# A change to a kernel

A Trainium2 kernel in raw Bass. Each change is traced through the code before it is run; then its result is given, and at the end why.

## The inputs

From the reference program:

~~~python
kernel_name = 'mk_gps_d1_gnn_r64_7f28a4'
~~~

The reference program's inputs, by name, type and shape:

~~~text
x: float32 [10000, 512]
src: int32 [12500]
dst: int32 [12500]
L0_gnn_W1: float32 [512, 1024]
L0_gnn_a_src1: float32 [4, 256]
L0_gnn_a_dst1: float32 [4, 256]
L0_gnn_b1: float32 [1024]
L0_gnn_W2: float32 [1024, 1024]
L0_gnn_a_src2: float32 [4, 256]
L0_gnn_a_dst2: float32 [4, 256]
L0_gnn_b2: float32 [1024]
L0_gnn_Wfc: float32 [1024, 512]
L0_gnn_bfc: float32 [512]
L0_mix_qkv_w: float32 [1536, 512]
L0_mix_qkv_b: float32 [1536]
L0_mix_out_w: float32 [512, 512]
L0_mix_out_b: float32 [512]
L0_mix_ln_gamma: float32 [512]
L0_mix_ln_beta: float32 [512]
L0_ffn_Wr: float32 [512, 8]
L0_ffn_br: float32 [8]
L0_ffn_W1: float32 [8, 512, 32]
L0_ffn_b1: float32 [8, 32]
L0_ffn_W2: float32 [8, 32, 512]
L0_ffn_b2: float32 [8, 512]
~~~

## The kernel

This version passes the check below. Parts that the changes do not touch are left out, as marked.

~~~python
import concourse.bass as bass
from concourse import mybir
from contextlib import ExitStack
f32 = mybir.dt.float32
f32r = mybir.dt.float32r
bf16 = mybir.dt.bfloat16
i32 = mybir.dt.int32
ALU = mybir.AluOpType
ACT = mybir.ActivationFunctionType
AX = mybir.AxisListType
P = 128
N = 10000
D = 512
HC = 1024
HEADS = 4
C = HC // HEADS
NT = -(-N // P)
LAST = N - (NT - 1) * P
NPAD = NT * P
HALF = 2 * C + 2 * HEADS
ALS, ALD = 2 * C, 2 * C + HEADS
ALS2, DEN = HALF + 2 * C, HALF + 2 * C + HEADS
ROW = 2 * HALF
# ... lines 24 to 26 left out
EP, EK = 125, 100
SLOTS = 64
NITEMS = -(-(NT + (EP * EK) // SLOTS + 4) // 4) * 4
IG = NITEMS // 4
PADSLOT = 16384 * 256 + 255
NEG = -1.0e30
# ... lines 33 to 39 left out
assert NITEMS % 4 == 0 and IG <= P
def head_at(h):
    return h * C if h < 2 else HALF + (h - 2) * C
def chunk_at(k):
    return k * P if k < 4 else HALF + (k - 4) * P
# ... lines 45 to 51 left out
    def mark(self, ins):
        ins.then_inc(self.sem, 1)
        self.n += 1
    def sync(self):
        self.eng.wait_ge(self.sem, self.base + self.n)
    def link(self, ins):
        self.mark(ins)
        self.sync()
def semaphores(nc, stack, suffix=""):
# ... lines 61 to 64 left out
    def sem(name):
        taken.append(nc.alloc_semaphore(name + suffix))
# ... lines 67 to 69 left out
def wait_apart(e, sem, value, carrier):
    e.wait_ge(sem, value)
    e.sem_inc(carrier, 1)
def build(nc, x, src, dst, W1, as1, ad1, b1, W2, as2, ad2, b2, Wfc, bfc, qkv_w, qkv_b, out_w, out_b,
# ... lines 74 to 77 left out
    slots = nc.dram_tensor("slot_table", (NITEMS * SLOTS, 1), i32)
    keep = ExitStack()
    with keep:
        def ksb(name, shape, dt=f32):
            return keep.enter_context(nc.sbuf_tensor(name, shape, dt))
        K = {}
        K["ident"] = ksb("ident", [P, P])
# ... lines 85 to 88 left out
        K["items"] = ksb("items", [1, 2 * NITEMS], i32)
        K["nitems"] = ksb("nitems", [1, 2], i32)
        K["iota"] = ksb("iota_node", [P, P])
        K["slot_src"] = ksb("slot_src", [2 * SLOTS, NITEMS], i32)
        K["slot_dst"] = ksb("slot_dst", [2 * SLOTS, NITEMS])
# ... lines 94 to 110 left out
def edges(nc, K, pre, src, dst, dram):
    with ExitStack() as st:
        def sb(name, shape, dt=f32):
            return st.enter_context(nc.sbuf_tensor(name, shape, dt))
# ... lines 115 to 122 left out
        iop = K["iota"]
        oh = sb("edge_in_tile", [EP, NT, EK], bf16)
        ol = sb("loop_in_tile", [EP, NT, EK], bf16)
        on = sb("at_node", [EP, EK, P], bf16)
        rk = sb("rank", [P, NT, EK])
        low = sb("earlier", [P, P], bf16)
        one = sb("ones_b", [P, P], bf16)
# ... lines 130 to 137 left out
        row = sb("item_row", [1, NITEMS])
        first = sb("item_first", [1, NITEMS])
        par = sb("item_parity", [1, NITEMS])
        offl = sb("item_base", [1, NITEMS])
        nn = sb("n_items_f", [1, 2])
        ni = sb("n_items_i", [1, 2], i32)
        pad = sb("pad_slots", [P, NITEMS * SLOTS // P], i32)
        zr = sb("zero_row", [P, NT])
        psa = [st.enter_context(nc.psum_tensor(f"ps_rank{i}", [P, 5 * EK], f32)) for i in range(2)]
        psb = [st.enter_context(nc.psum_tensor(f"ps_total{i}", [P, 5 * EK], f32)) for i in range(2)]
        psl = st.enter_context(nc.psum_tensor("ps_loops", [P, NT], f32))
        psi = st.enter_context(nc.psum_tensor("ps_items", [1, NITEMS], f32))
# ... lines 150 to 156 left out
        def _(e):
# ... lines 158 to 160 left out
            for h in range(2):
                e.dma_start(pre["w1"][:, :, h * HALF:h * HALF + 2 * C],
                            pre["src"]["w1"][:, h * 2 * C:(h + 1) * 2 * C].rearrange("(k p) n -> p k n", p=P)).then_inc(pre["loaded"], 16)
            for j, a in enumerate(pre["src"]["att"]):
                e.dma_start(pre["att"][:, j, :], a.rearrange("(o h) c -> o (h c)", o=1).to_broadcast([P, HC])).then_inc(pre["loaded"], 16)
# ... lines 166 to 170 left out
        def _(e):
            pc = Chain(e, pool)
            e.memset(pad[:, :], PADSLOT).then_inc(pads, 1)
            pc.mark(e.memset(K["ident"][:, :], 0.0))
# ... lines 175 to 179 left out
            pc.mark(e.affine_select(out=K["ident"][:, :], in_=K["ident"][:, :], compare_op=ALU.not_equal,
                                    fill=1.0, base=0, pattern=[[-1, P]], channel_multiplier=1))
            pc.mark(e.affine_select(out=K["incl"][:, :], in_=K["incl"][:, :], compare_op=ALU.is_gt,
                                    fill=0.0, base=0, pattern=[[1, P]], channel_multiplier=-1))
            pc.mark(e.affine_select(out=low[:, :], in_=low[:, :], compare_op=ALU.is_gt,
# ... lines 185 to 188 left out
            pc.mark(e.iota(iot[:, :], pattern=[[1, NT]], base=0, channel_multiplier=0,
                           allow_small_or_imprecise_dtypes=True))
            pc.mark(e.iota(iop[:, :], pattern=[[1, P]], base=0, channel_multiplier=0,
                           allow_small_or_imprecise_dtypes=True))
            pc.mark(e.iota(itp[:, :], pattern=[[IG, 4]], base=0, channel_multiplier=1,
                           allow_small_or_imprecise_dtypes=True))
            pc.mark(e.iota(par[:, :].rearrange("p (a b) -> p a b", b=2), pattern=[[0, NITEMS // 2], [1, 2]],
# ... lines 196 to 199 left out
        def _(e):
# ... lines 201 to 218 left out
            e.tensor_tensor(oh[:, :, :], iot[0:EP, :].unsqueeze(2).to_broadcast([EP, NT, EK]),
                            te[:, :].unsqueeze(1).to_broadcast([EP, NT, EK]), ALU.is_equal).then_inc(onehots, 1)
            e.tensor_tensor(ol[:, :, :], iot[0:EP, :].unsqueeze(2).to_broadcast([EP, NT, EK]),
                            tl[:, :].unsqueeze(1).to_broadcast([EP, NT, EK]), ALU.is_equal).then_inc(onehots, 1)
            e.tensor_tensor(on[:, :, :], iop[0:EP, :].unsqueeze(1).to_broadcast([EP, EK, P]),
                            lf[:, :].unsqueeze(2).to_broadcast([EP, EK, P]), ALU.is_equal).then_inc(onehots, 1)
            for j, (a, b) in enumerate(chunks):
                w = (b - a) * EK
                e.wait_ge(mm_done, j + 1)
                c.link(e.tensor_tensor_scan(rk[:, a:b, :].rearrange("p a b -> p (a b)"),
                                            wrap[:, 0:b - a, :].rearrange("p a b -> p (a b)"),
                                            psb[j % 2][:, 0:w], 0.0, ALU.mult, ALU.add))
# ... lines 231 to 235 left out
            c.link(e.tensor_scalar(cnt[:, :], cnt[:, :], float(SLOTS - 1), None, ALU.add))
# ... lines 237 to 242 left out
            c.link(e.tensor_scalar(base[:, :], base[:, :], float(SLOTS), None, ALU.mult))
            c.link(e.tensor_tensor(rk[0:EP, :, :], rk[0:EP, :, :],
                                   base[0:EP, :].unsqueeze(2).to_broadcast([EP, NT, EK]), ALU.add))
            c.link(e.tensor_tensor(rk[0:EP, :, :], rk[0:EP, :, :], oh[:, :, :], ALU.mult))
            c.link(e.tensor_reduce(pf[:, :], rk[0:EP, :, :].rearrange("p t k -> p k t"), axis=AX.X, op=ALU.add))
# ... lines 248 to 250 left out
            for g in range(4):
                c.link(e.tensor_scalar(cmp_[:, :], end[:, :], itp[:, g:g + 1], None, ALU.is_le))
                c.link(e.reduce_sum(tlt[:, g:g + 1], cmp_[:, :], axis=AX.X))
# ... lines 254 to 256 left out
            c.mark(e.tensor_copy(K["items"][:, 0:NITEMS], row[:, :]))
            c.link(e.memset(first[:, :], 1.0))
            c.link(e.tensor_tensor(first[:, 1:NITEMS], row[:, 1:NITEMS], row[:, 0:NITEMS - 1], ALU.not_equal))
# ... lines 260 to 263 left out
            c.link(e.tensor_copy(K["items"][:, NITEMS:2 * NITEMS], offl[:, :]))
# ... lines 265 to 270 left out
        def _(e):
            e.wait_ge(consts, 1)
            e.wait_ge(onehots, 1)
            for j, (a, b) in enumerate(chunks):
# ... lines 275 to 278 left out
                e.matmul(psb[j % 2][:, 0:w], one[0:EP, :], m, start=True, stop=True)
# ... lines 280 to 285 left out
            for g in range(4):
                last = e.matmul(psi[:, g * IG:(g + 1) * IG], tlt[0:IG, g:g + 1], K["ident"][0:IG, 0:IG],
                                start=True, stop=True)
            last.then_inc(items_row, 1)
def dense_in(nc, K, pre, wq, x, qkv_b, gamma, beta, dram):
    with ExitStack() as st:
        def sb(name, shape, dt=f32):
            return st.enter_context(nc.sbuf_tensor(name, shape, dt))
# ... lines 294 to 299 left out
def weights_in(nc, K, pre, st, w1, wkv, bkv, wq, qkv_b, gamma, beta):
    def sb(name, shape, dt=f32):
        return st.enter_context(nc.sbuf_tensor(name, shape, dt))
# ... lines 303 to 310 left out
    psb = [st.enter_context(nc.psum_tensor(f"ps_wb{i}", [P, D], f32)) for i in range(2)]
# ... lines 312 to 320 left out
    def _(e):
        for t, s in ((gc, gamma), (bc, beta), (qb, qkv_b[0:D])):
            e.dma_start(t[:, :], s.rearrange("(k p) -> p k", p=P), allow_slow_non_contiguous=True).then_inc(small_in, 16)
        e.dma_start(kvb[:, :], qkv_b[D:3 * D].rearrange("(o c) -> o c", o=1).to_broadcast([P, 2 * D])).then_inc(small_in, 16)
# ... lines 325 to 343 left out
    def _(e):
        for n, (b, k) in enumerate(BLOCKS):
            if n >= 2:
                e.wait_ge(taken, n - 1)
            for j in range(4):
                last = e.transpose(pst[n % 2][:, j * P:(j + 1) * P], qs[:, 4 * b + j, k * P:(k + 1) * P], K["ident"][:, :])
# ... lines 350 to 352 left out
        for b in range(2):
            for k in range(KD):
                e.matmul(psb[b][:, :], brep[:, k, :], raw[:, k, (b + 1) * D:(b + 2) * D], start=(k == 0), stop=(k == KD - 1))
# ... lines 356 to 360 left out
    def _(e):
        c = Chain(e, dv)
        for k in range(KD):
            c.link(e.tensor_tensor(paired(tmp[:, 1, k % 2, :]), halves(w1s[:, k, :]), paired(arep[:, 1, :]), ALU.mult))
            c.mark(e.reduce_sum(w1s[:, k, ALD:HALF], tmp[:, 1, k % 2, :].rearrange("p (h c) -> p h c", h=HEADS), axis=AX.X))
            e.wait_ge(pool_prod, k + 1)
            e.reduce_sum(w1s[:, k, ALS:ALD], tmp[:, 0, k % 2, :].rearrange("p (h c) -> p h c", h=HEADS), axis=AX.X).then_inc(folded, 1)
# ... lines 368 to 372 left out
        c.link(e.tensor_copy(w1s[:, :, ALS2:DEN], w1s[:, :, ALS:ALD]))
        for lo, hi in ((ALS, HALF), (ALS2, DEN)):
            c.mark(e.tensor_copy(w1[:, 0, :, lo:hi], w1s[:, :, lo:hi]))
        c.sync()
        for lo, hi in ((ALS, HALF), (ALS2, DEN)):
            c.mark(e.tensor_tensor(w1[:, 1, :, lo:hi], w1s[:, :, lo:hi], w1[:, 0, :, lo:hi].bitcast(f32), ALU.subtract))
        e.wait_ge(small_in, 64)
        e.tensor_copy(brep[:, :, :], bc[:, :].unsqueeze(2).to_broadcast([P, KD, P])).then_inc(rep_ready, 1)
# ... lines 381 to 385 left out
        for b in range(2):
            c.mark(e.tensor_tensor(bkv[:, b * D:(b + 1) * D], kvb[:, b * D:(b + 1) * D], psb[b][:, :], ALU.add))
        c.link(e.tensor_tensor(K["bq"][:, :], qb[:, :], psq[:, :], ALU.add))
def tiles_in(nc, K, st, w1, wkv, bkv, x, dram):
    def sb(name, shape, dt=f32):
        return st.enter_context(nc.sbuf_tensor(name, shape, dt))
# ... lines 392 to 410 left out
    names = ("var_ready roots_ready scales_ready xn_ready x_turned hi_ready lo_ready h_done h_taken den_ready "
             "k_done v_done k_taken v_taken kexp_ready kv_ready kvt_done kvt_taken x_free ho_free "
             "a_dve bn_seen slot_free slot_copied").split()
    S = {n: sem(n) for n in names}
# ... lines 415 to 419 left out
    def _(e):
        with e.Fori(0, TRIPS) as t:
            it = e.snap(t)
            for p in range(2):
                i = it * 2 + p
                e.wait_ge(S["xn_ready"], i + 1)
                e.dma_start(xb[:, p, :], x[bass.ds(i * P, P), :]).then_inc(x_in[p], 16)
# ... lines 427 to 430 left out
    def _(e):
        with e.Fori(0, EK // 2) as t:
            it = e.snap(t)
            for p in range(2):
                k = it * 2 + p
                e.tensor_copy(idx[:, p, 0:1], K["pos"][0:EP, bass.ds(k, 1)]).then_inc(S["slot_copied"], 1)
                e.tensor_copy(idx[:, p, 1:2], K["val"][0:EP, bass.ds(k, 1)]).then_inc(S["slot_copied"], 1)
                wait_apart(e, S["slot_copied"], k * 2 + 2, S["slot_free"])
                e.indirect_dma_start(out=dram["slots"].ap(), out_offset=bass.IndirectOffsetOnAxis(ap=idx[:, p, 0:1], axis=0),
                                     in_=idx[:, p, 1:2], in_offset=None, bounds_check=NITEMS * SLOTS - 1,
# ... lines 441 to 443 left out
    def _(e):
# ... lines 445 to 449 left out
        def normalise(i, p):
# ... lines 451 to 454 left out
            e.activation(xn[:, :], xb[:, p, :], ACT.Identity, bias=K["stat"][:, bass.ds(i, 1), 1],
                         scale=K["stat"][:, bass.ds(i, 1), 0]).then_inc(S["xn_ready"], 1)
# ... lines 457 to 460 left out
        def body(i, it, p, ahead=True):
# ... lines 462 to 465 left out
            q = K["stat"][:, bass.ds(i, 1), 2]
# ... lines 467 to 475 left out
            e.wait_ge(S["den_ready"], i + 1)
            e.dma_start(dram["h1t"].ap()[bass.ds(i * P, P), :], ho[:, p, :]).then_inc(h_out[p], 16)
# ... lines 478 to 487 left out
    def _(e):
        c = Chain(e, S["a_dve"])
        def stats(i, it, p):
# ... lines 491 to 499 left out
            s = K["stat"][:, bass.ds(i, 1), :]
            c.mark(e.tensor_copy(K["stat"][:, bass.ds(i, 1), 2], sq[:, 1:2]))
            c.link(e.reciprocal(K["stat"][:, bass.ds(i, 1), 0], sq[:, 0:1]))
            e.scalar_tensor_tensor(K["stat"][:, bass.ds(i, 1), 1], mv[:, 0:1], -1.0, K["stat"][:, bass.ds(i, 1), 0],
# ... lines 504 to 507 left out
        def body(i, it, p, ahead=True):
# ... lines 509 to 511 left out
            e.tensor_copy(ho[:, p, DEN:ROW], K["den0"][:, bass.ds(i, 1)].to_broadcast([P, HEADS])).then_inc(S["den_ready"], 1)
# ... lines 513 to 554 left out
    def _(e):
# ... lines 556 to 558 left out
        def turn(i):
            e.wait_ge(S["xn_ready"], i + 3)
            e.wait_ge(S["lo_ready"], i + 1)
            for k in range(KD):
                last = e.transpose(pst[:, k * P:(k + 1) * P], xn[:, k * P:(k + 1) * P], K["ident"][:, :])
# ... lines 564 to 571 left out
        def kv(n, p, rows=P):
            e.wait_ge(S["kv_ready"], n + 1)
            e.wait_ge(S["kvt_taken"], n + 1)
            for b in range(KD):
                o = (pskv0, pskv1)[b // 2][:, (b % 2) * (P + 1):(b % 2 + 1) * (P + 1)]
                last = e.matmul(o, kf[0:rows, p, b * P:(b + 1) * P], vf[0:rows, p, b, :], start=True, stop=True)
# ... lines 578 to 606 left out
def gat_weights(nc, K, st, layer, w, bcol, bias, W, att_s, att_d, dram):
    def sb(name, shape, dt=f32):
        return st.enter_context(nc.sbuf_tensor(f"{name}{layer}", shape, dt))
# ... lines 610 to 614 left out
    raw = sb("slots_raw", [IG, 4, SLOTS], i32)
    si, di = sb("slots_src_i", [IG, 4, SLOTS], i32), sb("slots_dst_i", [IG, 4, SLOTS], i32)
    sf = sb("slots_f", [IG, 2, 4, 2, SLOTS])
    ps = [st.enter_context(nc.psum_tensor(f"ps_slots{layer}{i}", [2 * SLOTS, NITEMS], f32)) for i in range(2)]
# ... lines 619 to 628 left out
    def _(e):
        if layer == 1:
            e.dma_start(raw[:, :, :], dram["slots"].ap().rearrange("(g i s) o -> i g (s o)", i=IG, s=SLOTS)).then_inc(s_in, 16)
            for j, a in enumerate((att_s, att_d)):
                e.dma_start(arep[:, j, :], a.rearrange("(o h) c -> o (h c)", o=1).to_broadcast([P, HC])).then_inc(a_in, 16)
# ... lines 634 to 641 left out
            e.activation(product_part(w[:, 0, k, :]), product_part(ws[:, k, :]), ACT.Copy).then_inc(w_hi, 1)
    def low(e, k):
        return e.tensor_tensor(product_part(w[:, 1, k, :]), product_part(ws[:, k, :]), product_part(w[:, 0, k, :]).bitcast(f32),
                               ALU.subtract)
    @block.gpsimd
    def _(e):
        if layer == 1:
            e.wait_ge(a_in, 32)
        for k in range(KH):
            if layer == 1:
                e.wait_ge(w_in[k], 16)
                if k >= 2:
                    e.wait_ge(folded, k - 1)
                e.tensor_tensor(paired(tmp[:, 0, k % 2, :]), halves(ws[:, k, :]), paired(arep[:, 0, :]), ALU.mult).then_inc(pool_prod, 1)
            if k % 2 == 0:
                e.wait_ge(w_hi, k + 1)
                low(e, k).then_inc(pool_lo, 1)
        e.wait_ge(pool_lo, KH // 2)
    @block.vector
    def _(e):
        c = Chain(e, dv)
        if layer == 1:
            e.wait_ge(s_in, 16)
            c.mark(e.tensor_scalar(si[:, :, :], raw[:, :, :], 8, None, ALU.arith_shift_right))
            c.mark(e.tensor_scalar(di[:, :, :], raw[:, :, :], 255, None, ALU.bitwise_and))
            c.sync()
            for h in range(2):
                c.mark(e.tensor_scalar(sf[:, 0, :, h, :], si[:, :, :], 2.0, float(h), ALU.mult, ALU.add))
                c.mark(e.tensor_copy(sf[:, 1, :, h, :], di[:, :, :]))
            c.sync()
            e.engine_nop().then_inc(parts, 1)
            e.wait_ge(turned, 1)
            c.mark(e.tensor_copy(K["slot_src"][:, :], ps[0][:, :]))
            c.mark(e.tensor_copy(K["slot_dst"][:, :], ps[1][:, :]))
            e.wait_ge(a_in, 32)
        for k in range(KH):
            if layer == 1:
                e.wait_ge(w_in[k], 16)
                c.link(e.tensor_tensor(paired(tmp[:, 1, k % 2, :]), halves(ws[:, k, :]), paired(arep[:, 1, :]), ALU.mult))
                c.mark(e.reduce_sum(ws[:, k, ALD:HALF], tmp[:, 1, k % 2, :].rearrange("p (h c) -> p h c", h=HEADS), axis=AX.X))
                e.wait_ge(pool_prod, k + 1)
                e.reduce_sum(ws[:, k, ALS:ALD], tmp[:, 0, k % 2, :].rearrange("p (h c) -> p h c", h=HEADS), axis=AX.X)\
                 .then_inc(folded, 1)
            if k % 2:
                e.wait_ge(w_hi, k + 1)
                c.mark(low(e, k))
        if layer == 1:
            e.wait_ge(folded, KH)
            c.sync()
            c.link(e.tensor_copy(ws[:, :, ALS2:DEN], ws[:, :, ALS:ALD]))
            for lo, hi in ((ALS, HALF), (ALS2, DEN)):
                c.mark(e.tensor_copy(w[:, 0, :, lo:hi], ws[:, :, lo:hi]))
            c.sync()
            for lo, hi in ((ALS, HALF), (ALS2, DEN)):
                c.mark(e.tensor_tensor(w[:, 1, :, lo:hi], ws[:, :, lo:hi], w[:, 0, :, lo:hi].bitcast(f32), ALU.subtract))
        c.sync()
    @block.tensor
    def _(e):
        if layer == 1:
            e.wait_ge(parts, 1)
            for j in range(2):
                for g in range(4):
                    last = e.matmul(ps[j][:, g * IG:(g + 1) * IG], sf[:, j, g, :, :].rearrange("i h s -> i (h s)"),
                                    K["ident"][0:IG, 0:IG], start=True, stop=True)
            last.then_inc(turned, 1)
def gat_items(nc, K, st, layer, w, bcol, table, result):
    def sb(name, shape, dt=f32):
        return st.enter_context(nc.sbuf_tensor(f"{name}{layer}", shape, dt))
    sem = semaphores(nc, st, str(layer))
    def ps(name, rows=P):
        return st.enter_context(nc.psum_tensor(f"{name}{layer}", [rows, D], f32))
    first = layer == 1
    OW = ROW if first else D
    SH = HEADS * SLOTS
    state = sb("state", [P, 4, ROW])
    flat = state[:, :, :].rearrange("p a b -> p (a b)")
# ... lines 718 to 729 stand in the diff
    ee = sb("exponents", [P, SH + HEADS])
    ex = sb("weights", [P, SH + HEADS])
    dn = sb("den_part", [P, 3, HEADS])
    cs = sb("base_scale", [P, HEADS])
    pr = sb("alpha", [P, 2, 2, SLOTS])
    pt = sb("alpha_t", [P, 2 * P])
    ff = sb("features_t", [P, 2, D])
    ft = sb("features_t_parts", [P, 2, 2, HC], f32r)
# ... lines 738 to 744 stand in the diff
    tab, res = table.ap(), result.ap()
    half_rows = tab.rearrange("n (a b) -> (n a) b", a=2)
    block = st.enter_context(nc.Block())
    def pairs(e):
        return e.value_load(K["nitems"][0:1, 0:1], min_val=1, max_val=NITEMS // 2 - 2)
    def base_of(e, i):
        return e.value_load(K["items"][0:1, bass.ds(i + NITEMS, 1)], min_val=0, max_val=3 * ROW)
    def tile_of(e, i):
        return e.value_load(K["items"][0:1, bass.ds(i, 1)], min_val=0, max_val=NT - 1)
    @block.sync
    def _(e):
        for p in range(2):
            e.sem_inc(h_out[p], 16)
        def load(i, p):
            t = tile_of(e, i)
            e.dma_start(state[:, p, :], tab[bass.ds(t * P, P), :]).then_inc(loaded[p], 16)
        load(0, 0)
        load(1, 1)
        e.wait_ge(S["combined"], 2)
        load(2, 0)
        n = pairs(e)
        with e.Fori(0, n) as tt:
            it = e.snap(tt)
            for p in range(2):
                i = e.snap(it * 2 + p)
                e.wait_ge(S["combined"], i + 3)
                load(i + 3, 1 - p)
                t = tile_of(e, i)
                if first:
                    e.wait_ge(S["h2_taken"], i + 2)
                    e.wait_ge(S["den_ready"], i + 2)
                else:
                    e.wait_ge(S["h0_taken"], i + 3)
                e.sem_inc(S["ended"], 1)
                wait_apart(e, h_out[1 - p], it * 16 + (16, 32)[p], S["ended"])
                e.dma_start(res[bass.ds(t * P, P), :], ho[:, p, :]).then_inc(h_out[p], 16)
        for p in range(2):
            wait_apart(e, h_out[p], n * 16 + 16, S["ended"])
            wait_apart(e, loaded[p], n * 16 + (32, 16)[p], S["ended"])
    @block.gpsimd
    def _(e):
        e.sem_inc(S["second_ready"], 1)
        def index(i, p):
            e.tensor_copy(ix[:, p:p + 1], K["slot_src"][:, bass.ds(i, 1)]).then_inc(S["index_ready"], 1)
        def gather(i, p):
            wait_apart(e, S["index_ready"], i + 1, S["pool_apart"])
# ... lines 791 to 796 stand in the diff
        e.memset(gr[:, :, :], 0.0)
        index(0, 0)
# ... lines 799 to 804 stand in the diff
        n = pairs(e)
        with e.Fori(0, n) as tt:
            it = e.snap(tt)
            for p in range(2):
                i = e.snap(it * 2 + p)
                second_low(i, p)
# ... lines 811 to 816 stand in the diff
    def _(e):
        e.sem_inc(S["pt_ready"], 1)
        e.sem_inc(S["f_ready"], 1)
        e.sem_inc(S["h0_taken"], 1 if first else 2)
        e.sem_inc(S["h1_taken"], 1)
        e.sem_inc(S["h2_taken"], 1)
        def exps(i):
            e.wait_ge(S["e_ready"], i + 1)
            e.activation(ex[:, :], ee[:, :], ACT.Exp).then_inc(S["x_ready"], 1)
        def alphas(i):
            e.wait_ge(S["b_done"], i + 2)
            e.activation(pt[:, :], psp[:, 0:2 * P], ACT.Copy).then_inc(S["pt_ready"], 1)
        def features(i, j):
            n = i * 2 + j
            e.wait_ge(S["turned"], n + 1)
            e.wait_ge(S[("first_ready", "second_ready")[j]], i + 1)
            for b in range(4):
                last = e.activation(ff[:, j, b * P:(b + 1) * P], pst[:, b * P:(b + 1) * P], ACT.Relu,
                                    bias=bcol[:, 4 * j + b:4 * j + b + 1])
            last.then_inc(S["f_ready"], 1)
        def high(i, p, j):
            e.wait_ge(S["f_ready"], i * 2 + j + 2)
            e.wait_ge(last_done, i + 1)
            e.activation(ft[:, p, 0, j * D:(j + 1) * D], ff[:, j, :], ACT.Copy).then_inc(S[("first_hi", "second_hi")[j]], 1)
        exps(0)
        alphas(0)
        exps(1)
        features(0, 0)
        high(0, 0, 0)
        features(0, 1)
        n = pairs(e)
        with e.Fori(0, n) as tt:
            it = e.snap(tt)
            for p in range(2):
                i = e.snap(it * 2 + p)
                alphas(i + 1)
                high(i, p, 1)
                exps(i + 2)
                if first:
                    e.wait_ge(S["h0_done"], i + 1)
                    e.wait_ge(h_out[p], it * 16 + 16)
                    e.activation(ho[:, p, 0:CUT], psh0[:, 0:CUT], ACT.Copy).then_inc(S["h0_taken"], 1)
                features(i + 1, 0)
                high(i + 1, 1 - p, 0)
                features(i + 1, 1)
                if first:
                    e.wait_ge(S["h1_done"], i + 1)
                    e.activation(ho[:, p, CUT:2 * CUT], psh1[:, 0:CUT], ACT.Copy).then_inc(S["h1_taken"], 1)
                    e.wait_ge(S["h2_done"], i + 3)
                    e.activation(ho[:, p, 2 * CUT:WEXT], psh2[:, 0:WEXT - 2 * CUT], ACT.Copy).then_inc(S["h2_taken"], 1)
                else:
                    e.wait_ge(S["h0_done"], i + 3)
                    e.wait_ge(h_out[p], it * 16 + 16)
                    e.activation(ho[:, p, :], (psh0, psh1)[p][:, :], ACT.Copy).then_inc(S["h0_taken"], 1)
    @block.vector
    def _(e):
        c = Chain(e, S["b_dve"])
        e.sem_inc(S["s_taken"], 1)
# ... lines 875 to 885 stand in the diff
            e.wait_ge(S["a_done"], i + 1)
            als = gr[:, p, ALS:ALD]
            c.mark(e.tensor_copy(yh[:, :], als))
# ... lines 889 to 895 stand in the diff
            e.tensor_tensor(ft[:, p, 1, 0:D], ff[:, 0, :], ft[:, p, 0, 0:D].bitcast(f32), ALU.subtract).then_inc(S["first_ready"], 1)
# ... lines 897 to 914 stand in the diff
            e.tensor_tensor(ee[:, 0:SH].rearrange("p (h s) -> p h s", h=HEADS), s[:, :, :],
                            z2[:, 0:HEADS].unsqueeze(2).to_broadcast([P, HEADS, SLOTS]), ALU.subtract).then_inc(S["e_ready"], 1)
        def softmax_weights(i, p, o):
            new = state[:, 2 + p, :]
            bd = flat[:, bass.ds(o + DEN, HEADS)]
            e.wait_ge(S["x_ready"], i + 1)
            xe = ex[:, 0:SH].rearrange("p (h s) -> p h s", h=HEADS)
            c.mark(e.tensor_tensor(dn[:, 1, :], ex[:, SH:SH + HEADS], bd, ALU.mult))
            c.link(e.reduce_sum(dn[:, 0, :], xe, axis=AX.X))
            c.link(e.tensor_tensor(new[:, DEN:ROW], dn[:, 0, :], dn[:, 1, :], ALU.add))
            c.link(e.reciprocal(dn[:, 2, :], new[:, DEN:ROW]))
            e.wait_ge(S["combined"], i + 1)
            e.wait_ge(S["b_done"], i + 1)
            c.mark(e.tensor_tensor(cs[:, :], dn[:, 1, :], dn[:, 2, :], ALU.mult))
            e.tensor_tensor(pr[:, :, :, :].rearrange("p a g s -> p g a s"), xe.rearrange("p (g a) s -> p g a s", g=2),
                            dn[:, 2, :].rearrange("p (g a) -> p g a", g=2).unsqueeze(3).to_broadcast([P, 2, 2, SLOTS]), ALU.mult)\
             .then_inc(S["p_ready"], 1)
        def combine(i, p, o):
            e.wait_ge(S["c_done"], i + 1)
            e.wait_ge(S["p_ready"], i + 1)
            e.wait_ge(S["combined"], i + 1)
            for h in range(HEADS):
                a = (psa0, psa1)[h // 2][:, (h % 2) * C:(h % 2 + 1) * C]
                last = e.scalar_tensor_tensor(state[:, 2 + p, head_at(h):head_at(h) + C], flat[:, bass.ds(o + head_at(h), C)],
                                              cs[:, h:h + 1], a, ALU.mult, ALU.add)
            last.then_inc(S["combined"], 1)
        prepare(0, 0, 0)
        base = [base_of(e, i) for i in range(2)]
        softmax_exponents(0, 0, 0, base[0])
        softmax_weights(0, 0, base[0])
        prepare(1, 0, 1)
        softmax_exponents(1, 0, 1, base[1])
        combine(0, 0, base[0])
        softmax_weights(1, 1, base[1])
        start = c.n - before
        n = pairs(e)
        with e.Fori(0, n) as tt:
            it = e.snap(tt)
            c.base, c.n = e.snap(it * start + (start + before)), 0
            for p in range(2):
                i = e.snap(it * 2 + p)
                prepare(i + 2, it + 1, p)
                base = [base[1] if p else base_of(e, i + 1), base_of(e, i + 2)]
                first_low(i, p)
                softmax_exponents(i + 2, it + 1, p, base[1])
                combine(i + 1, 1 - p, base[0])
                softmax_weights(i + 2, p, base[1])
                if first:
                    t = tile_of(e, i)
                    e.wait_ge(h_out[p], it * 16 + 16)
                    e.tensor_copy(ho[:, p, DEN:ROW], K["den0"][:, bass.ds(t, 1)].to_broadcast([P, HEADS])).then_inc(S["den_ready"], 1)
            assert c.n == start, (c.n, start)
    @block.tensor
    def _(e):
        e.sem_inc(S["a_done"], 1)
        e.sem_inc(S["b_done"], 1)
        e.sem_inc(last_done, 2)
# ... lines 972 to 978 stand in the diff
            wait_apart(e, S["pt_ready"], i + 1, S["pe_apart"])
            for j in range(2):
                last = e.transpose(psp[:, j * P:(j + 1) * P], pr[:, j, :, :].rearrange("p g s -> p (g s)"), K["ident"][:, :])
            last.then_inc(S["b_done"], 1)
        def aggregate(i, p):
            e.wait_ge(S["pt_ready"], i + 2)
            e.wait_ge(S["combined"], i + 1)
            for j in range(2):
                for g in range(2):
                    rows, cols = slice(g * SLOTS, (g + 1) * SLOTS), slice(j * C, (j + 1) * C)
                    last = e.matmul((psa0, psa1)[g][:, cols], pt[rows, j * P:(j + 1) * P], gr[rows, p, cols], start=True, stop=True)
            last.then_inc(S["c_done"], 1)
        def turn(i, p, j):
            e.wait_ge(S["combined"], i + 2)
            e.wait_ge(S["f_ready"], i * 2 + j + 1)
            for b in range(4):
                k = 4 * j + b
                last = e.transpose(pst[:, b * P:(b + 1) * P], state[:, 2 + p, chunk_at(k):chunk_at(k) + P], K["ident"][:, :])
            last.then_inc(S["turned"], 1)
        def product(out, p, ks, c0, c1):
            for k in ks:
                for n, (a, b) in enumerate(((0, 0), (0, 1), (1, 0))):
# ... lines 1001 to 1006 stand in the diff
        aggregate(0, 0)
        turn(0, 0, 0)
        turn(0, 0, 1)
        n = pairs(e)
        with e.Fori(0, n) as tt:
            it = e.snap(tt)
            for p in range(2):
                i = e.snap(it * 2 + p)
                h0 = psh0 if first or p == 0 else psh1
                turn_alpha(i + 1)
                spread(i + 2)
                e.wait_ge(S["first_ready"], i + 2)
                e.wait_ge(S["h0_taken"], i + 1)
                c0, c1 = BANKS[0] if first else (0, D)
                out = h0[:, 0:c1 - c0]
                early = (0, 1, 2) if first else (0, 1)
                product(out, p, early, c0, c1)
                aggregate(i + 1, 1 - p)
                product(out, p, [k for k in range(4) if k not in early], c0, c1)
                e.wait_ge(S["second_ready"], i + 2)
                if first:
                    product(out, p, (4, 5, 6, 7), c0, c1).then_inc(S["h0_done"], 1)
                    e.wait_ge(S["h1_taken"], i + 1)
                    c0, c1 = BANKS[1]
                    product(psh1[:, 0:c1 - c0], p, (0,), c0, c1)
                    turn(i + 1, 1 - p, 0)
                    product(psh1[:, 0:c1 - c0], p, (1, 2, 3, 4, 5, 6, 7), c0, c1).then_inc(S["h1_done"], 1)
                    e.wait_ge(S["h2_taken"], i + 1)
                    c0, c1 = BANKS[2]
                    product(psh2[:, 0:c1 - c0], p, (0,), c0, c1)
                    turn(i + 1, 1 - p, 1)
                    product(psh2[:, 0:c1 - c0], p, (1, 2, 3, 4, 5, 6, 7), c0, c1).then_inc(S["h2_done"], 1)
                else:
                    product(h0[:, :], p, (4,), 0, D)
                    turn(i + 1, 1 - p, 0)
                    product(h0[:, :], p, (5, 6), 0, D)
                    turn(i + 1, 1 - p, 1)
                    product(h0[:, :], p, (7,), 0, D).then_inc(S["h0_done"], 1)
def tail(nc, K, wq, x, bfc, out_w, out_b, Wr, br, fW1, fb1, fW2, fb2, out, dram):
    with ExitStack() as st:
        def sb(name, shape, dt=f32):
            return st.enter_context(nc.sbuf_tensor(name, shape, dt))
        T = dict(mw=sb("mix_out_w", [P, 2, KD, D], f32r), w1=sb("expert_w1", [P, 2, KD, 2 * P], f32r),
                 w2=sb("expert_w2", [P, 2, 2, D], f32r), wr=sb("router_w", [P, 2, KD, NE], f32r),
                 b2=sb("expert_b2", [NE, 2, D], f32r), ks=sb("ksum_by_head", [P, KD, NE]), bias=sb("bias_rep", [P, D]),
                 br=sb("router_b_rep", [P, GT, NE]), b1=sb("expert_b1_c", [P, 2]), sel=sb("expert_rows", [NE, 2 * P], f32r), head=sb("head_rows", [NE, D], f32r),
                 tri=sb("earlier_b", [P, P], bf16), one=sb("ones_bf", [P, P], bf16), i8=sb("iota_8", [P, NE]))
        with ExitStack() as prep:
            tail_weights(nc, K, prep, T, bfc, out_w, out_b, Wr, br, fW1, fb1, fW2, fb2)
        tail_groups(nc, K, st, T, wq, x, out, dram)
def tail_weights(nc, K, st, T, bfc, out_w, out_b, Wr, br, fW1, fb1, fW2, fb2):
    def sb(name, shape, dt=f32):
        return st.enter_context(nc.sbuf_tensor(name, shape, dt))
    sem = semaphores(nc, st)
    ow = sb("out_w_rows", [P, KD, D])
    owt = sb("out_w_t", [P, KD, D])
    w1s, w2s, wrs, b2s = sb("ew1_stage", [P, KD, 2 * P]), sb("ew2_stage", [P, 2, D]), sb("wr_stage", [P, KD, NE]), sb("eb2_stage", [NE, D])
    ob = sb("out_b_rep", [P, D])
    brs = sb("br_stage", [P, NE])
    bm = sb("head_mask", [P, P])
    sels = sb("rows_stage", [NE, 2 * P + D])
    kvm = sb("kv_masked", [P, KD, P])
    kvt = sb("kv_turned", [P, KD, P])
    pst = [st.enter_context(nc.psum_tensor(f"ps_owt{i}", [P, D], f32)) for i in range(2)]
    psm = [st.enter_context(nc.psum_tensor(f"ps_mw{i}", [P, D], f32)) for i in range(2)]
    ow_in, rest_in, act_in, mask, turned, taken, kv_masked, products, p_taken, dv, pool = (sem(n) for n in (
        "ow_loaded", "tail_loaded", "tail_small_loaded", "mask_ready", "ow_turned", "ow_taken", "kv_masked_ready", "mix_products",
        "mix_taken", "tail_dve", "tail_pool"))
    block = st.enter_context(nc.Block())
    @block.sync
    def _(e):
        e.dma_start(ow[:, :, :], out_w.rearrange("(b p) c -> p b c", p=P)).then_inc(ow_in, 16)
        for k in range(KD):
            e.dma_start(w1s[:, k, :].rearrange("p (e f) -> p e f", e=NE),
                        fW1[:, k * P:(k + 1) * P, :].rearrange("e p f -> p e f")).then_inc(rest_in, 16)
# ... lines 1082 to 1086 left out
    def _(e):
        e.dma_start(T["bias"][:, :], bfc.rearrange("(o c) -> o c", o=1).to_broadcast([P, D])).then_inc(act_in, 16)
        e.dma_start(ob[:, :], out_b.rearrange("(o c) -> o c", o=1).to_broadcast([P, D])).then_inc(act_in, 16)
        e.dma_start(brs[:, :], br.rearrange("(o c) -> o c", o=1).to_broadcast([P, NE])).then_inc(act_in, 16)
# ... lines 1091 to 1099 left out
    def _(e):
# ... lines 1101 to 1104 left out
        c.mark(e.iota(T["i8"][:, :], pattern=[[1, NE]], base=0, channel_multiplier=0, allow_small_or_imprecise_dtypes=True))
# ... lines 1106 to 1114 left out
        e.engine_nop().then_inc(mask, 1)
    @block.tensor
    def _(e):
        e.wait_ge(ow_in, 16)
        for k in range(KD):
            if k >= 2:
                e.wait_ge(taken, k - 1)
            for j in range(4):
                last = e.transpose(pst[k % 2][:, j * P:(j + 1) * P], ow[:, j, k * P:(k + 1) * P], K["ident"][:, :])
# ... lines 1124 to 1126 left out
        for k in range(KD):
            last = e.transpose(pst[0][:, k * P:(k + 1) * P], kvm[:, k, :], K["ident"][:, :])
# ... lines 1129 to 1135 left out
    def _(e):
        c = Chain(e, dv)
        e.wait_ge(mask, 1)
# ... lines 1139 to 1143 left out
        e.tensor_tensor(kvm[:, :, :], K["kv"][:, :, 0:P], bm[:, :].unsqueeze(1).to_broadcast([P, KD, P]), ALU.mult)\
# ... lines 1145 to 1156 left out
        c.mark(e.tensor_copy(T["br"][:, :, :], brs[:, :].unsqueeze(1).to_broadcast([P, GT, NE])))
# ... lines 1158 to 1162 left out
def tail_groups(nc, K, st, T, wq, x, out, dram):
    def sb(name, shape, dt=f32):
        return st.enter_context(nc.sbuf_tensor(name, shape, dt))
# ... lines 1166 to 1193 left out
    names = ("xn_ready dve_apart chain_b xt_hi xt_lo t_turned sum_a sum_b sum_ready q_done q_taken qrelu_ready q_ready m_done m_taken rs_ready "
             "n_done qn_ready qp_hi qp_lo o_done z_ready var_ready sd_ready zs_ready zn_ready zn_ready_pool z_turned zt_hi zt_lo "
             "rt_done lt_ready r_done lg_ready re_ready sel_ready c_done c_taken gate_ready gt_done gs_hi gs_lo h_done h_taken g_done "
             "hg_ready hs_hi hs_lo w_done out_ready tail_chain pe_apart_t pool_apart_t r_taken").split()
    S = {n: sem("t_" + n) for n in names}
# ... lines 1199 to 1213 left out
        before = u < 0
# ... lines 1215 to 1217 left out
    REST = NT - FULL * GT
# ... lines 1219 to 1228 left out
    def _(e):
        HALF = REST - 1
        def tiles(a, g, j0, j1):
            return a[bass.ds(g * GN + j0 * P, (j1 - j0) * P), :].rearrange("(j p) d -> p j d", p=P)
        y = dram["yt"].ap()
        def load(g):
            e.wait_ge(S["sum_ready"], g * GT + GT)
            e.dma_start(xb[:, 0:HALF, :], tiles(x, g, 0, HALF)).then_inc(x_in, 16)
            if isinstance(g, int) and g == FULL:
                e.dma_start(xb[0:LAST, HALF, :], x[(NT - 1) * P:N, :]).then_inc(x_in2, 16)
                e.dma_start(yb[:, 0:REST, :], tiles(y, g, 0, REST)).then_inc(y_in, 16)
            else:
                e.dma_start(xb[:, HALF:GT, :], tiles(x, g, HALF, GT)).then_inc(x_in2, 16)
# ... lines 1242 to 1249 left out
    def _(e):
# ... lines 1251 to 1254 left out
        def body(r, a, b, ahead):
# ... lines 1256 to 1270 left out
            if b:
# ... lines 1272 to 1276 left out
                if not (isinstance(g, int) and g == NG - 1):
                    e.dma_start(out[bass.ds(g * GN, GN), :].rearrange("(j p) d -> p j d", p=P), ob[:, :, :]).then_inc(stored, 16)
# ... lines 1279 to 1285 left out
    def _(e):
# ... lines 1287 to 1298 left out
        def normed(g, n_x):
            e.wait_ge(x_in, n_x)
            e.wait_ge(x_in2, n_x)
            for j in range(GT):
                e.wait_ge(S["sum_ready"], g * GT + GT)
                s = K["stat"]
                e.activation(xn[:, j, :], xb[:, j, :], ACT.Identity, bias=s[:, bass.ds(g * GT + j, 1), 1],
                             scale=s[:, bass.ds(g * GT + j, 1), 0]).then_inc(S["xn_ready"], 1)
# ... lines 1307 to 1366 left out
    def _(e):
# ... lines 1368 to 1382 left out
        def body(r, a, b, ahead):
# ... lines 1384 to 1390 left out
            if a:
                for j in range(GT):
# ... lines 1393 to 1397 left out
                    e.scalar_tensor_tensor(t1[:, j, :], xn[:, j, :], s[:, bass.ds(r * GT + j, 1), 2], xb[:, j, :], ALU.mult, ALU.add)\
# ... lines 1399 to 1471 left out
        wide = lambda i: t4[:, i, :].unsqueeze(2).to_broadcast([P, GT, NE])
        def choose(g):
# ... lines 1474 to 1477 left out
            cb.link(e.tensor_reduce(v(0), lg[:, :, :], axis=AX.X, op=ALU.max))
            e.tensor_tensor(lg[:, :, :], lg[:, :, :], wide(0), ALU.subtract).then_inc(S["lg_ready"], 1)
            e.wait_ge(S["re_ready"], g + 1)
            cb.link(e.reduce_sum(v(1), pe[:, :, :], axis=AX.X))
# ... lines 1482 to 1494 left out
            it8 = T["i8"][:, :].unsqueeze(1).to_broadcast([P, GT, NE])
            cb.mark(e.tensor_tensor(s0[:, :, :], it8, i8f[:, :, 0:1].to_broadcast([P, GT, NE]), ALU.is_equal))
            cb.mark(e.tensor_tensor(s1[:, :, :], it8, i8f[:, :, 1:2].to_broadcast([P, GT, NE]), ALU.is_equal))
# ... lines 1498 to 1502 left out
        def gates(g):
            e.wait_ge(S["c_done"], g + 1)
            e.wait_ge(S["c_taken"], g + 1)
            cb.link(e.tensor_tensor(po[:, :, :], psc[:, 0:GT * NE].rearrange("p (j e) -> p j e", j=GT),
                                   run[:, :].unsqueeze(1).to_broadcast([P, GT, NE]), ALU.add))
            e.tensor_tensor(run[:, :], run[:, :], psc[:, GT * NE:(GT + 1) * NE], ALU.add).then_inc(S["c_taken"], 1)
            cb.link(e.tensor_scalar(po[:, :, :], po[:, :, :], float(CAP), None, ALU.is_lt))
            cb.link(e.tensor_tensor(tw[:, :, :], tw[:, :, :], po[:, :, :], ALU.mult))
            cb.link(e.reduce_sum(v(3), tw[:, :, :], axis=AX.X))
# ... lines 1512 to 1518 left out
    def _(e):
        PARTS = ((0, 0), (0, 1), (1, 0))
        def turn_x(g, tiles):
            for j in tiles:
# ... lines 1523 to 1529 left out
                for k in range(KD):
                    last = e.transpose(pst[j % 2][:, k * P:(k + 1) * P], xn[:, j, k * P:(k + 1) * P], K["ident"][:, :])
                last.then_inc(S["t_turned"], 1)
        def turn_z(g, tiles):
            for j in tiles:
# ... lines 1535 to 1544 left out
                for k in range(KD):
                    last = e.transpose(pst[j % 2][:, k * P:(k + 1) * P], xn3[:, j, k * P:(k + 1) * P], K["ident"][:, :])
# ... lines 1547 to 1567 left out
        def body(r, a, b, ahead):
# ... lines 1569 to 1586 left out
            if b:
# ... lines 1588 to 1596 left out
                for j in range(GT):
                    last = e.transpose(pss[:, j * NE:(j + 1) * NE], lt[:, j * P:(j + 1) * P], K["ident"][0:NE, 0:NE])
# ... lines 1599 to 1620 left out
            if b:
                e.wait_ge(S["gate_ready"], g + 1)
                e.wait_ge(S["r_taken"], g + 2)
                for j in range(GT):
                    last = e.transpose(pss[0:NE, j * P:(j + 1) * P], ga[:, j, :], K["ident"][:, :])
# ... lines 1626 to 1634 left out
            for kind, j in MIXED:
# ... lines 1636 to 1644 left out
                if b and kind == "w":
                    wait_bank(e, r, "w", j, a, b)
                    wait_apart(e, S["hs_lo"], g * 2 + 4, S["pe_apart_t"])
                    t = slice(j * P, (j + 1) * P)
# ... lines 1649 to 1677 left out
~~~

## The check

Each version is built for the chip and then run in the instruction-level simulator with its race detector on. The run must end, and the outputs must be finite and agree with the reference within bounds. A version can fail by a data race, a semaphore race, a deadlock, NaN or inf, wrong values, a read of memory that it has not written, or a refusal by the build. The simulator fills memory that was never written with NaN and refuses most reads of bytes that still belong to an earlier tile.

## Change 1, to the kernel above

~~~diff
--- before.py
+++ after.py
@@ -718,12 +718,13 @@
     gr = sb("edge_rows", [P, 2, HALF])
     ix = sb("edge_index", [P, 2], i32)
     dm = sb("edge_node", [P, P], f32r)
-    y = sb("edge_logit_diag", [P, 5, SLOTS], f32r)
+    y = sb("edge_logit_diag", [P, HEADS, SLOTS], f32r)
+    not_at = sb("edge_not_node", [P, P], f32r)
+    absent = sb("minus_diag", [P, HEADS, SLOTS], f32r)
     twin = sb("ident_twice", [P, SLOTS])
     below = sb("minus_below", [P, 1])
     yh = sb("edge_logit_high", [P, HEADS], f32r)
     yw = sb("edge_logit_parts", [P, HEADS])
-    pen = sb("mask", [P, SLOTS])
     s = sb("logits", [P, HEADS, SLOTS])
     mx = sb("edge_max", [P, HEADS])
     z2 = sb("new_old_max", [P, 2 * HEADS])
@@ -738,7 +739,7 @@
     ho = sb("next_rows", [P, 2, OW])
     psb, psp, psa0, psa1, pst, psh0, psh1, psh2 = (ps(n) for n in ("ps_b", "ps_p", "ps_a0", "ps_a1", "ps_t", "ps_h0", "ps_h1", "ps_h2"))
     names = ("d_ready a_done s_taken e_ready x_ready p_ready b_done pt_ready c_done combined turned f_ready first_hi second_hi "
-             "first_ready second_ready h0_done h1_done h2_done h0_taken h1_taken h2_taken den_ready index_ready b_dve ended pool_apart pe_apart").split()
+             "first_ready second_ready h0_done h1_done h2_done h0_taken h1_taken h2_taken den_ready index_ready n_ready neg_ready b_dve ended pool_apart pe_apart").split()
     S = {n: sem(n) for n in names}
     last_done = S["h2_done" if first else "h0_done"]
     gathered, loaded, h_out = ([sem(f"{n}{p}_") for p in range(2)] for n in ("gathered", "loaded", "rows_out"))
@@ -791,6 +792,10 @@
             e.indirect_dma_start(out=gr[:, p, :], out_offset=None, in_=half_rows,
                                  in_offset=bass.IndirectOffsetOnAxis(ap=ix[:, p:p + 1], axis=0),
                                  bounds_check=2 * N - 1, oob_is_err=False).then_inc(gathered[p], 16)
+        def others(i):
+            wait_apart(e, S["a_done"], i + 1, S["pool_apart"])
+            for rows, op in ((slice(0, SLOTS), ALU.is_lt), (slice(SLOTS, P), ALU.is_gt)):
+                e.tensor_scalar(not_at[rows, :], K["iota"][rows, :], K["slot_dst"][rows, bass.ds(i, 1)], None, op).then_inc(S["n_ready"], 1)
         def second_low(i, p):
             wait_apart(e, S["second_hi"], i + 1, S["pool_apart"])
             e.tensor_tensor(ft[:, p, 1, D:HC], ff[:, 1, :], ft[:, p, 0, D:HC].bitcast(f32), ALU.subtract).then_inc(S["second_ready"], 1)
@@ -799,6 +804,9 @@
         index(1, 1)
         gather(0, 0)
         gather(1, 1)
+        others(0)
+        others(1)
+        others(2)
         e.wait_ge(S["c_done"], 1)
         index(2, 0)
         gather(2, 0)
@@ -811,6 +819,7 @@
                 wait_apart(e, S["c_done"], i + 2, S["pool_apart"])
                 index(i + 3, 1 - p)
                 gather(i + 3, 1 - p)
+                others(i + 3)
         for p in range(2):
             wait_apart(e, gathered[p], n * 16 + (32, 16)[p], S["pool_apart"])
     @block.scalar
@@ -875,11 +884,11 @@
         e.sem_inc(S["combined"], 1)
         e.sem_inc(S["first_ready"], 1)
         e.sem_inc(S["den_ready"], 1)
-        c.mark(e.tensor_copy(y[:, 4, :], K["ident"][:, 0:SLOTS]))
         c.mark(e.tensor_tensor(twin[:, :], K["ident"][:, 0:SLOTS], K["ident"][:, SLOTS:P], ALU.add))
         c.mark(e.memset(below[0:SLOTS, :], 0.0))
         c.mark(e.memset(below[SLOTS:P, :], -1.0))
         c.sync()
+        e.tensor_scalar(absent[:, :, :], twin[:, :].unsqueeze(1).to_broadcast([P, HEADS, SLOTS]), NEG, None, ALU.mult).then_inc(S["neg_ready"], 1)
         before = c.n
         def prepare(i, it, p):
             e.wait_ge(gathered[p], it * 16 + 16)
@@ -889,7 +898,7 @@
             e.tensor_scalar(dm[:, :], K["iota"][:, :], K["slot_dst"][:, bass.ds(i, 1)], None, ALU.is_equal)
             c.sync()
             c.link(e.scalar_tensor_tensor(yw[:, :], yh[:, :].bitcast(f32), below[:, 0:1], als, ALU.mult, ALU.add))
-            e.tensor_tensor(y[:, 0:HEADS, :], twin[:, :].unsqueeze(1).to_broadcast([P, HEADS, SLOTS]),
+            e.tensor_tensor(y[:, :, :], twin[:, :].unsqueeze(1).to_broadcast([P, HEADS, SLOTS]),
                             yw[:, :].unsqueeze(2).to_broadcast([P, HEADS, SLOTS]), ALU.mult).then_inc(S["d_ready"], 1)
         def first_low(i, p):
             e.wait_ge(S["first_hi"], i + 1)
@@ -897,18 +906,17 @@
         def softmax_exponents(i, it, p, o):
             new = state[:, 2 + p, :]
             e.wait_ge(S["a_done"], i + 2)
-            c.link(e.tensor_scalar(pen[:, :], psb[:, SH:SH + SLOTS], -1.0, -NEG, ALU.add, ALU.mult))
-            e.tensor_tensor(s[:, :, :], psb[:, 0:SH].rearrange("p (h s) -> p h s", h=HEADS),
-                            pen[:, :].unsqueeze(1).to_broadcast([P, HEADS, SLOTS]), ALU.add).then_inc(S["s_taken"], 1)
-            e.wait_ge(S["s_taken"], i + 2)
-            c.link(e.tensor_reduce(mx[:, :], s[:, :, :], axis=AX.X, op=ALU.max))
+            spread = psb[:, 0:SH].rearrange("p (h s) -> p h s", h=HEADS)
+            c.link(e.tensor_reduce(mx[:, :], spread, axis=AX.X, op=ALU.max))
             e.wait_ge(loaded[p], it * 16 + 16)
             bm, ba = (flat[:, bass.ds(o + k, HEADS)] for k in (ALS, ALD))
             c.mark(e.tensor_copy(new[:, ALD:HALF], ba))
             c.link(e.tensor_tensor(new[:, ALS:ALD], mx[:, :], bm, ALU.max))
             c.mark(e.tensor_tensor(z2[:, HEADS:2 * HEADS], bm, new[:, ALD:HALF], ALU.add))
             c.mark(e.tensor_tensor(z2[:, 0:HEADS], new[:, ALS:ALD], new[:, ALD:HALF], ALU.add))
-            c.link(e.tensor_tensor(s[:, :, :], s[:, :, :], new[:, ALD:HALF].unsqueeze(2).to_broadcast([P, HEADS, SLOTS]), ALU.add))
+            e.tensor_tensor(s[:, :, :], spread, new[:, ALD:HALF].unsqueeze(2).to_broadcast([P, HEADS, SLOTS]), ALU.add).then_inc(S["s_taken"], 1)
+            e.wait_ge(S["s_taken"], i + 2)
+            c.sync()
             c.mark(e.scalar_tensor_tensor(z2[:, :], z2[:, :], 0.2, z2[:, :], ALU.mult, ALU.max))
             c.link(e.scalar_tensor_tensor(s[:, :, :], s[:, :, :], 0.2, s[:, :, :], ALU.mult, ALU.max))
             e.tensor_tensor(ee[:, SH:SH + HEADS], z2[:, HEADS:2 * HEADS], z2[:, 0:HEADS], ALU.subtract)
@@ -972,7 +980,9 @@
         def spread(i):
             e.wait_ge(S["d_ready"], i + 1)
             e.wait_ge(S["s_taken"], i + 1)
-            e.matmul(psb[:, 0:SH + SLOTS], dm[:, :], y[:, :, :].rearrange("p a b -> p (a b)"), start=True, stop=True)\
+            e.matmul(psb[:, 0:SH], dm[:, :], y[:, :, :].rearrange("p a b -> p (a b)"), start=True, stop=False)
+            e.wait_ge(S["n_ready"], i * 2 + 2)
+            e.matmul(psb[:, 0:SH], not_at[:, :], absent[:, :, :].rearrange("p a b -> p (a b)"), start=False, stop=True)\
              .then_inc(S["a_done"], 1)
         def turn_alpha(i):
             e.wait_ge(S["p_ready"], i + 1)
@@ -1001,6 +1011,7 @@
                     last = e.matmul(out, ft[:, p, a, k * P:(k + 1) * P], w[:, b, k, c0:c1],
                                     start=(k == 0 and n == 0), stop=(k == KH - 1 and n == 2))
             return last
+        e.wait_ge(S["neg_ready"], 1)
         spread(0)
         turn_alpha(0)
         spread(1)
~~~

### Trace

1. The diff, hunk by hunk.
   - Tensors: `y` shrinks from 5 to `HEADS` (4) rows of 64. `not_at` [128,128] f32r and `absent` [128,4,64] f32r are new, and `pen` goes.
   - Semaphores: `n_ready` and `neg_ready` are new.
   - GpSimd: `others(i)` writes `not_at` in two halves of 64 partitions. It is called for 0, 1, 2 and then `i + 3`.
   - Vector start: `absent` is built from `twin` and signals `neg_ready`.
   - `prepare`: `y` is written whole.
   - `softmax_exponents`: the max is read straight from `psb`, the add of `ald` reads `psb` and signals `s_taken`, and the wait on it moves down.
   - Tensor: `spread` becomes two matmuls into `psb[:, 0:256]`, with a wait on `n_ready` between them and a wait on `neg_ready` before `spread(0)`.

2. Arithmetic of the mask. `twin[q, s]` is 1 where q mod 64 = s. `not_at[q, n]` is 1 for q < 64 when n < dst[q], and for q >= 64 when n > dst[q]. `sf` copies `di` to both h, so rows s and s + 64 share a dst. For node n and slot s the second product is therefore -1e30 once if n != dst, and zero if equal. Both halves cannot fire together, so no -2e30 arises.

3. Pad slots: `PADSLOT` has 255 in its low byte, so n < 255 holds for every n. The lower row gives -1e30 and the upper gives 0. `dm` is 0 there. That equals the old `(0 - 1) * 1e30`.

4. Does the present slot lose precision? The first product gives high part plus remainder, as before. The second adds 0 * -1e30 and 0 * 0, all zero. f32r rounding of -1e30 shifts only a masked value, whose exponential is 0 either way. No infinity appears, since 1e30 is well inside fp32 and leaky scaling shrinks it to -2e29.

5. PSUM. `start=True, stop=False` then `start=False, stop=True` cover the same 256 columns of one bank, 1024 bytes. No other matmul on the tensor queue falls between the two, and none writes `psb` elsewhere. The first sets the bits of all columns, the second adds. The Trainium skill's page on PSUM states this rule for a group. The old columns 256 to 319 have no reader left, because `pen` is gone.

6. Can `spread(i+1)` overwrite `psb` during a read? Two vector reads exist: the max, closed by `c.link`, and the add into `s`, which signals `s_taken`. `spread(i+1)` waits for `s_taken >= i+2`, which with the initial 1 means i+1 adds. The max was completed before that add was issued. Closed.

7. `s` itself: the leaky step reads `s` after `e.wait_ge(S["s_taken"], i + 2)`, which is its own writer's completion. `z2` has two marks, then `c.sync()`. `new[:, ALD:HALF]` is a mark followed by a link, so the add sees it. The overwrite of `s` by the next item follows the previous `x_ready` wait, which needed `e_ready`, whose instruction read `s`. Closed.

8. Chain count. Whatever one call of each helper counts, the prologue has two of each of prepare, exponents and weights, and the loop body the same. `before = c.n` is read after the new instruction, which does not count. `assert c.n == start` holds.

9. `absent`: `twin` is complete at `c.sync()`, and the tensor engine waits `neg_ready >= 1` before anything reads `absent`. All 128 partitions and 256 elements are written.

10. `not_at` values in the prologue. `others(0)` needs `a_done >= 1`, met by `e.sem_inc(S["a_done"], 1)`; `n_ready` becomes 2. `spread(0)` waits for 2, then `a_done` is 2. `others(1)` waits for 2 and brings `n_ready` to 4. `spread(1)` waits for 4, and `a_done` is 3. `others(2)` waits for 3 and brings it to 6. So each overwrite follows the completion of the matmul that read the previous contents, and `n_ready` cannot run ahead: at `spread(i)` its maximum is 2i+2.

11. Does the blocking GpSimd wait for `spread(1)` close a cycle? `spread(1)` needs `prepare(1)`, which needs `gathered[1]` 16; `gather(1, 1)` is issued before `others`. It also needs `turn_alpha(0)`, fed by `softmax_weights(0)` through item 0's exponents. None asks GpSimd for item 2. `aggregate(0)` follows `spread(1)` on the tensor queue, and GpSimd waits for `c_done` after. No cycle.

12. First loop trip, i = 0: the tensor engine runs `spread(2)`, needing `n_ready >= 6`, already given, and `d_ready` 3 from `gather(2, 0)`. Then `aggregate(1)` raises `c_done`. GpSimd, past `c_done >= 2`, gathers item 3 and runs `others(3)` with `a_done >= 4`. `spread(2)` precedes `aggregate(1)` on the tensor queue, so that is satisfied. A middle trip i = 10 is the same: `others(13)` needs `a_done >= 14`, given by `spread(12)` in that same trip.

13. Last trip i = 2n-1: `others(2n+2)` needs `a_done` 2n+3. The spreads run are 0 to 2n+1, which is 2n+2 increments plus 1, so 2n+3. Met. The column is at most NITEMS - 2 with n at most NITEMS/2 - 2, inside `slot_dst`.

14. The last two `n_ready` increments have no waiter. Could the write still be running when the block closes and the bytes are reused? The final `p_ready` from `softmax_weights(2n+1)` also has no waiter: `combine` stops at 2n+1 and `turn_alpha` at the same value. That shows a trailing unwaited increment on Vector only. How the block ends, and how `semaphores` returns its entries, are not printed, so a small doubt stays for GpSimd.

15. Reuse of `dm` and `y`: `prepare(i)` waits `a_done >= i+1`, signalled by the second matmul. The Trainium skill's TensorE page has matmuls completing in program order, so the first has read them. Closed.

16. Legality. GpSimd touches only SBUF: iota, slot_dst, not_at, starting at partition 0 or 64 on every operand. Its f32r output matches `second_low`. Its partitions stay within each core, with no cross-core read. Vector's max and add each have one PSUM input. The local name `spread` in the vector function does not meet the tensor function of that name. Space grows 1536 - 512 = 1024 bytes per partition; the total cannot be formed from the printed lines.

17. Weighing. No certain fault emerges. The riskiest new access is GpSimd's overwrite of the single `not_at`, closed by `wait_apart(e, S["a_done"], i + 1, S["pool_apart"])` together with the tensor's `n_ready` wait. The residue is the trailing GpSimd write at block end and unprinted space. The forecast is a pass.

Verdict before the run: it passes the check (chance of passing: 86 in 100).

### Result

The version failed with a data race.

~~~text
RaceCondition: Serialization hazard (Pool instruction with Q7 core 4 reading SBUF partitions 64-79 then Pool instruction with Q7 core 0 reading SBUF partitions 64-79): the earlier instruction completes at semaphore $130 >= 16 and engine Pool has only waited for $130 >= 0 when the current instruction issues; two Q7 cores both reading, or both writing, the same 16 SBUF partitions at the same time can corrupt data and hang the Pool engine (seen on trn2 hardware). Make the Pool engine wait for the earlier instruction's completion before it issues the current one.
Earlier instruction:
I-1841 :  PL DMACopy out=[dt.float32@edge_rows1_set:[[1040, 128], [1, 520]]] in=[dt.float32@h1_table_set:[[520, 20224], [1, 520]], dt.int32@edge_index1_set:[[2, 128], [1, 1]], R[Pool_val_19999_1839]] queue=qPoolDynamic mode=Copy oob_is_err=False cce_op=AluOpType.bypass single_packet=False ant_dge_precooked=False  update:S[gathered0_1]+=16
Current instruction:
I-1850 :  PL TensorScalarPtr out=[dt.float32r@edge_not_node1_set+8192:[[128, 64], [1, 128]]] in=[dt.float32@iota_node_set+8192:[[128, 64], [1, 128]], dt.float32@slot_dst_set+17920:[[280, 64], [1, 1]]] op0=AluOpType.is_gt reverse0=False op1=AluOpType.bypass reverse1=False apply_transpose=False is_tensor_scalar_addr=False is_scalar_tensor_tensor=False is_tensor_tensor_scan=False negate_second_output=False  update:S[n_ready1]++1
~~~

## Trying a fix

The message pairs `gather(0, 0)`, which completes at `gathered0` >= 16 while Pool has waited only for 0, with the `is_gt` half of `others`. Q7 cores are counted from an operand's start partition. The gather's index starts at partition 0, so core 4 reads partitions 64-79. The second half starts at partition 64, so core 0 reads them. The `a_done` wait in `others` does not cover the gather. The line with `slice(SLOTS, P)` set this off; step 16's claim that partitions stay within each core is false. A repair can use either a wait for the gather or matching cores. One instruction from partition 0 over all 128 gives matching cores at every call, without holding Pool for a gather. No other printed Pool compute operand starts at 64.

~~~diff
--- before.py
+++ after.py
@@ -795,6 +795,5 @@
         def others(i):
             wait_apart(e, S["a_done"], i + 1, S["pool_apart"])
-            for rows, op in ((slice(0, SLOTS), ALU.is_lt), (slice(SLOTS, P), ALU.is_gt)):
-                e.tensor_scalar(not_at[rows, :], K["iota"][rows, :], K["slot_dst"][rows, bass.ds(i, 1)], None, op).then_inc(S["n_ready"], 1)
+            e.tensor_scalar(not_at[:, :], K["iota"][:, :], K["slot_dst"][:, bass.ds(i, 1)], None, ALU.not_equal).then_inc(S["n_ready"], 1)
         def second_low(i, p):
             wait_apart(e, S["second_hi"], i + 1, S["pool_apart"])
@@ -889,5 +888,5 @@
         c.mark(e.memset(below[SLOTS:P, :], -1.0))
         c.sync()
-        e.tensor_scalar(absent[:, :, :], twin[:, :].unsqueeze(1).to_broadcast([P, HEADS, SLOTS]), NEG, None, ALU.mult).then_inc(S["neg_ready"], 1)
+        e.tensor_scalar(absent[:, :, :], twin[:, :].unsqueeze(1).to_broadcast([P, HEADS, SLOTS]), 0.5 * NEG, None, ALU.mult).then_inc(S["neg_ready"], 1)
         before = c.n
         def prepare(i, it, p):
@@ -982,5 +981,5 @@
             e.wait_ge(S["s_taken"], i + 1)
             e.matmul(psb[:, 0:SH], dm[:, :], y[:, :, :].rearrange("p a b -> p (a b)"), start=True, stop=False)
-            e.wait_ge(S["n_ready"], i * 2 + 2)
+            e.wait_ge(S["n_ready"], i + 1)
             e.matmul(psb[:, 0:SH], not_at[:, :], absent[:, :, :].rearrange("p a b -> p (a b)"), start=False, stop=True)\
              .then_inc(S["a_done"], 1)
~~~

Core k now reads and writes partitions 16k to 16k+15 in `others`, as in the gather, so the named pair is gone. With `not_equal` rows s and s + 64 both fire; each adds half of `NEG`, and the sum is again -1e30. `n_ready` rises by one per item, and `spread(i)` waits for i + 1. Space is unchanged. The remaining risks are the trailing `n_ready` increment and a fault hidden behind the first. A pass is likely. Chance of passing: 85 in 100.

The patched version was refused by the build.

~~~text
AssertionError: tensor_scalar on nc.gpsimd: op0=not_equal and op1=bypass must each be one of bypass, add, subtract, mult, max, min, is_equal, is_gt, is_ge, is_le, is_lt, the Pool engine's TENSOR_SCALAR op set (neuron-cc: NCC_IXCG966 "Instruction engine check failed (Pool)"; a bit-vector op pair is a Vector-engine-only form there, NCC_IBIR766). not_equal and the bit-vector ops run on nc.vector.tensor_scalar; divide, pow, mod and abs_max on neither engine's tensor_scalar
  line 606, in gat: gat_items(nc, K, st, layer, w, bcol, table, result)
  line 785, in gat_items: @block.gpsimd
  line 806, in _: others(0)
  line 797, in others: e.tensor_scalar(not_at[:, :], K["iota"][:, :], K["slot_dst"][:, bass.ds(i, 1)], None, ALU.not_equal).then_inc(S["n_ready"], 1)
~~~

### A second try, on top of the first

The first fault's cause stands untested: the build refused the first patch before any run, so that patch fell short. Its instruction used `ALU.not_equal`, and the message lists what `tensor_scalar` on `nc.gpsimd` takes: `is_equal`, `subtract` and others, but not `not_equal`. A repair can form the mask, up to its sign, in one instruction over all 128 partitions from the listed operations. `is_equal` followed by `subtract` of 1.0 gives 0 where n is dst and -1 elsewhere. The sign then moves to `absent`: with -0.5 * `NEG` its diagonal holds +5e29, so each of the rows s and s + 64 adds -5e29, and the sum is -1e30. Where n is dst both add 0, so the first product keeps its digits. Only these two lines change.

~~~diff
--- before.py
+++ after.py
@@ -795,5 +795,5 @@
         def others(i):
             wait_apart(e, S["a_done"], i + 1, S["pool_apart"])
-            e.tensor_scalar(not_at[:, :], K["iota"][:, :], K["slot_dst"][:, bass.ds(i, 1)], None, ALU.not_equal).then_inc(S["n_ready"], 1)
+            e.tensor_scalar(not_at[:, :], K["iota"][:, :], K["slot_dst"][:, bass.ds(i, 1)], 1.0, ALU.is_equal, ALU.subtract).then_inc(S["n_ready"], 1)
         def second_low(i, p):
             wait_apart(e, S["second_hi"], i + 1, S["pool_apart"])
@@ -888,5 +888,5 @@
         c.mark(e.memset(below[SLOTS:P, :], -1.0))
         c.sync()
-        e.tensor_scalar(absent[:, :, :], twin[:, :].unsqueeze(1).to_broadcast([P, HEADS, SLOTS]), 0.5 * NEG, None, ALU.mult).then_inc(S["neg_ready"], 1)
+        e.tensor_scalar(absent[:, :, :], twin[:, :].unsqueeze(1).to_broadcast([P, HEADS, SLOTS]), -0.5 * NEG, None, ALU.mult).then_inc(S["neg_ready"], 1)
         before = c.n
         def prepare(i, it, p):
~~~

Both operations stand in the printed list, and every operand still starts at partition 0, so core k stays on partitions 16k to 16k+15 and the race named first should be gone. The masked sum is -1e30, and the counts of `n_ready` match the wait for i + 1. The new risk is a pointer scalar beside an immediate in one Pool instruction; the trailing `n_ready` increment remains. Neither looks likely to fail. Chance of passing: 82 in 100.

The patched version passed the check.

The pass confirms that a mask compare from partition 0, over all 128 partitions, removes the race; the patched version was not run on a chip. It cures the fault with no added wait and gives up only the two-half mask. "either a wait for the gather" falls short: `index(2, 0)` follows `others(2)` with only `c_done` >= 1 awaited, which does not cover that upper half. The trailing `n_ready` increment went unreported.

## Why change 1 failed

The rule that decides the case is the message's own: two cores must not both read, or both write, the same 16 partitions at once, even where the bytes differ. Cores are counted from the operand's start partition. Before the change every printed Pool compute instruction beside the gathers started at partition 0, so one core served each group.

A chip is at risk too: the message reports corruption and a Pool hang seen on trn2.

The trace in hindsight. Step 16 went wrong: "starting at partition 0 or 64 on every operand" is followed by "Its partitions stay within each core, with no cross-core read". That assumed the core count of start 0 for both halves. Listing the Pool neighbours of `others(0)` would have shown `gather(0, 0)` and `gather(1, 1)` in flight with no wait on `gathered`. In the loop `gather(i + 3, 1 - p)` stands directly before `others(i + 3)`, so the same clash is likely there in the failing version (the message names only the first pair).

In step 14, 2n+1 is to be read as the `p_ready` count that the last `combine` and `turn_alpha` wait for; their last item is 2n. The trailing Pool write doubted there remains in the patched version: `others(2n+2)` brings `n_ready` to 2n+3, while the last spread, `spread(2n+1)`, waits for 2n+2. It was not reported.

To carry over. When a change adds or moves a Pool compute instruction, or drops a wait, recount the Q7 cores from each operand's start partition. Compare them with every earlier Pool instruction not yet waited for, descriptor-generating gathers included, and with the later ones issued before its own completion is waited for, even where only reads overlap and the bytes differ.
